# A change to a kernel

A Trainium2 kernel in raw Bass. Each change is traced through the code before it is run; then its result is given, and at the end why.

## The inputs

The reference program's inputs, by name, type and shape:

~~~text
x: float32 [3125, 128]
src: int32 [53125]
dst: int32 [53125]
edge_attr_4: float32 [53125, 4]
edge_type_64: int32 [53125]
L0_gnn_W_w: float32 [128, 128]
L0_gnn_W_b: float32 [128]
L0_gnn_a_w: float32 [4, 64]
L0_gnn_a_b: float32 [4]
L1_gnn_W: float32 [128, 128]
L2_gnn_agg_W: float32 [128, 128]
L2_gnn_agg_b: float32 [128]
L2_gnn_edge_W1: float32 [4, 128]
L2_gnn_edge_b1: float32 [128]
L2_gnn_edge_W2: float32 [128, 1]
L2_gnn_edge_b2: float32 [1]
L2_gnn_upd_W1: float32 [256, 128]
L2_gnn_upd_b1: float32 [128]
L2_gnn_upd_W2: float32 [128, 128]
L2_gnn_upd_b2: float32 [128]
L2_gnn_ln_g: float32 [128]
L2_gnn_ln_b: float32 [128]
L2_gnn_res_W: float32 [128, 128]
L3_gnn_W_self: float32 [128, 128]
L3_gnn_b_self: float32 [128]
L3_gnn_W_msg: float32 [128, 128]
L3_gnn_b_msg: float32 [128]
L3_gnn_rel_emb: float32 [64, 128]
~~~

## The kernel

This version passes the check below. Parts that the changes do not touch are left out, as marked.

~~~python
import concourse.bass as bass
from concourse import mybir
from contextlib import ExitStack
# ... lines 4 to 9 stand in the diff
AX = mybir.AxisListType.X
P = 128
F = 128
H = 4
FH = F // H
U = 4
ROW0 = F + H
KW = F + 2 * H
KB = 3
VW = ROW0 + 1
GW = 160
BT = 6
# ... lines 22 to 25 left out
NREL = 64
# ... lines 27 to 30 left out
SLOPE = 0.2
# ... lines 32 to 38 stand in the diff
RG = 3
RANK0 = 4096.0
def gnn_kernel(nc, ins, out):
    N = ins["x"].shape[0]
    E = ins["src"].shape[0]
    NB = -(-N // P)
    LASTR = N - (NB - 1) * P
    NN = NB * P
    GE = U * P
    NCH = -(-E // (16 * P)) * 16
    NG = NCH // U
    FULLP = E // GE
    REM = E - FULLP * GE
    CW = min(20, NCH)
    JN = NB + 1
    NT = NB * JN
    HT = JN // 2
    HW = HT * P
    NU = 2 * NB
    NBATCH = -(-NT // BT)
    BANKS = -(-NB // 4)
    BP = 4 * BANKS
# ... lines 61 to 63 left out
    NCK = -(-NB // ACH)
# ... lines 65 to 90 left out
    def even(q):
        n, more = divmod(NB, BANKS)
        b = n * q + min(q, more)
        return range(b, b + n + (q < more))
    def even_cols(q):
        return slice(even(q)[0] * P, (even(q)[-1] + 1) * P)
    def even_width(q):
        return len(even(q)) * P
    def even_spot(b):
        q = [q for q in range(BANKS) if b in even(q)][0]
        return 4 * q + b - even(q)[0]
    def even_need(i):
        return 1 + [q for q in range(BANKS) if blocks(i)[-1] in even(q)][0]
    def batch(k):
        return range(BT * k, min(BT * k + BT, NT))
# ... lines 106 to 117 left out
    CHUNKS = []
# ... lines 119 to 125 left out
    def at(x):
# ... lines 127 to 144 left out
    def even_nodes(q):
        return slice(even(q)[0], even(q)[-1] + 1)
# ... lines 147 to 157 left out
    tab = [nc.dram_tensor("tab0", (NN, ROW0), fp32, kind="Internal").ap()]
# ... lines 159 to 165 stand in the diff
    ctx = ExitStack()
    with ctx:
        def sb(name, shape, dt=fp32):
            return ctx.enter_context(nc.sbuf_tensor(name, shape, dt))
        def sem(name):
            return ctx.enter_context(nc.semaphore(name))
# ... lines 172 to 183 left out
        ring = sb("ring", [P, 16640], bf16)
        big = sb("big", [P, 12928])
        X = sb("X", [P, NB, F])
        XT = sb("XT", [P, NN])
# ... lines 188 to 202 left out
        comb = big[:, 8912:8912 + 5 * NCH // 2].bitcast(bf16).rearrange("p (k c) -> p k c", k=5)
        ewp = big[:, 9952:9952 + 3 * NCH // 2].bitcast(bf16).rearrange("p (k c) -> p k c", k=3)
# ... lines 205 to 218 left out
        NBC = NB * CW
# ... lines 220 to 226 left out
        Wp = ring[:, 6240:6240 + 2 * PAYS * NBC].rearrange("p (b w c k t) -> p b w c k t", w=2, c=CW, k=3, t=2)
# ... lines 228 to 231 left out
        IB = ring[:, 13740:13740 + NBC].rearrange("p (b c) -> p b c", c=CW)
        OH1 = 128 * 4
# ... lines 234 to 252 stand in the diff
        g_oh = vo[:, 280:280 + P]
        g_ohm = vo[:, 410:410 + P]
# ... lines 255 to 266 left out
        far_rows = XT[:, 1152 + NT:1152 + NT + FBUF * F].rearrange("p (r f) -> p r f", f=F)
        SLr2 = XT[:, 1152:1152 + NT].bitcast(bf16).rearrange("p (t d) -> p t d", d=2)
# ... lines 269 to 275 stand in the diff
        SS = vo[:, 2 * NCH:4 * NCH].bitcast(i32).rearrange("p (k c) -> p k c", k=2)
        TY = sb("TY", [P, NCH])
# ... lines 278 to 285 left out
        iotam = sb("iotam", [P, P])
        iotab = sb("iotab", [P, P], bf16)
        pcol = sb("pcol", [P, 1])
        pcolm = sb("pcolm", [P, 1])
        ident = sb("ident", [P, P])
# ... lines 291 to 295 left out
        zeros = sb("zeros", [1, 512], bf16)
# ... lines 297 to 303 stand in the diff
        cntb = sb("cntb", [P, NB])
# ... lines 305 to 339 left out
        S = sb("S", [4, U, P])
# ... lines 341 to 353 left out
        zz = sb("zz", [P, NB, H])
        wself = sb("wself", [P, NB, H])
# ... lines 356 to 380 left out
        PS = ctx.enter_context(nc.psum_tensor("PS", [P, 4096], fp32))
        def bank(i):
            return PS[:, 512 * i:512 * (i + 1)]
# ... lines 384 to 387 left out
        pool_consts = sem("pool_consts")
# ... lines 389 to 393 left out
        w_in = sem("w_in")
# ... lines 395 to 413 stand in the diff
        heads_ready = sem("heads_ready")
# ... lines 415 to 428 left out
        slots_cp = sem("slots_cp")
# ... lines 430 to 437 left out
        ext_ready = sem("ext_ready")
# ... lines 439 to 449 stand in the diff
        hots_dst = sem("hots_dst")
# ... lines 451 to 457 left out
        hots_wide = sem("hots_wide")
        cnt_ready = sem("cnt_ready")
        rc_tr = sem("rc_tr")
        rc_cp = sem("rc_cp")
# ... lines 462 to 473 left out
        pairs_ready = sem("pairs_ready")
# ... lines 475 to 489 stand in the diff
        mm2 = sem("mm2")
# ... lines 491 to 530 left out
        def norm_wait(eng, n, piece=2):
# ... lines 532 to 548 left out
        def gen_past(L):
            return sum(gen_total(n) for n in range(1, L))
# ... lines 551 to 557 stand in the diff
            return s % 2 == 0
        def widened(eng, s):
            acts = sum(1 for n in range(s + 1) if on_act(n))
            if acts:
                eng.wait_ge(wide_act, acts)
            if s + 1 - acts:
                eng.wait_ge(wide_dve, s + 1 - acts)
        def chunk_of(s):
# ... lines 566 to 579 stand in the diff
                sp.dma_start(edge_raw[r0:r1, k, :], ins[name][r0 * GE:r1 * GE].rearrange("(p j) -> p j", j=GE)).then_inc(edges_in, 16)
# ... lines 581 to 631 left out
            for h in range(RBUF, NU):
                if h >= 2 * RBUF:
                    sp.wait_ge(hots_src, 2 * (h - RBUF + 1))
# ... lines 635 to 637 left out
            with sp.If(general == 1):
# ... lines 639 to 656 stand in the diff
            for r in range(ABUF):
                sp.wait_ge(adj_io[r], adj_stored(r))
# ... lines 659 to 677 left out
# ... lines 678 to 688 stand in the diff
                        sp.wait_ge(g_step[1], gen_past(2) + gen_total(2))
                if n == 2 * NCK:
                    with sp.If(general == 1):
# ... lines 692 to 697 left out
# ... lines 698 to 704 stand in the diff
                    sp.dma_start(crel3[0:NREL, q % 2, 0:w], crel_d[q][:, 0:w]).then_inc(crel_io[q % 2], 16)
# ... lines 706 to 723 left out
        def _(pool):
            G = nc.gpsimd
# ... lines 726 to 730 left out
            G.memset(attr[MAIN:P, :], 0.0).then_inc(pool_consts, 1)
            pool.wait_ge(pool_consts, 1)
            G.memset(zeros[:, :], 0.0).then_inc(pool_consts, 1)
            G.memset(onesb[:, :], 1.0).then_inc(pool_consts, 1)
            G.memset(SLc[:, :, :, :], 0.0).then_inc(pool_consts, 1)
            G.memset(attrS[:, :, ATT:ATW], 1.0).then_inc(pool_consts, 1)
# ... lines 737 to 744 stand in the diff
                G.tensor_copy(Wp[:, b, 0, :, :, :], comb[:, 2:5, bass.ds(at, CW)].rearrange("p k c -> p c k").unsqueeze(3).to_broadcast([P, CW, 3, 2])).then_inc(win_cp, 1)
            pool.wait_ge(attr_tr, 4)
            G.tensor_copy(IN, iota_i[:, :].unsqueeze(2).to_broadcast([P, P, CW])).then_inc(pool_consts, 1)
            for h in range(2):
                cs = slice(16 * HALF[h][0], 16 * (HALF[h][-1] + 1))
                pool.wait_ge(ew_act, 3 * h + 2)
                G.tensor_tensor(ewr[:, cs], EW[:, cs], ewp[:, 0, cs], ALU.subtract).then_inc(ew_sub, 1)
                pool.wait_ge(ew_act, 3 * h + 3)
                pool.wait_ge(ew_sub, 2 * h + 1)
                G.tensor_tensor(ewp[:, 2, cs], ewr[:, cs], ewp[:, 1, cs], ALU.subtract).then_inc(ew_sub, 1)
# ... lines 755 to 763 stand in the diff
# ... lines 764 to 846 left out
        def _(act):
# ... lines 848 to 929 left out
            def slots_copy(b):
# ... lines 931 to 937 stand in the diff
# ... lines 938 to 945 left out
            def slots_twice(some):
                ts = slice(some[0] * JN, (some[-1] + 1) * JN)
                n = len(some) * JN
                act.wait_ge(slots_cp, some[-1] + 1)
                C.copy(SLr2[:, ts, :], SLr[:, 1, ts].unsqueeze(2).to_broadcast([P, n, 2])).then_inc(pairs_ready, 1)
# ... lines 951 to 956 stand in the diff
            for n in range(NSTEP):
# ... lines 958 to 970 left out
                for q in range(BANKS):
                    if n == row_step(q):
# ... lines 973 to 976 left out
                        C.copy(rowsb[0:m, q % 2, :, :], bankb(7)[0:m, 0:2 * P].rearrange("p (k l) -> p k l", k=2)).then_inc(row_cp, 1)
                if n == TWICE:
                    slots_twice(range(0, NB - 1))
# ... lines 980 to 986 stand in the diff
# ... lines 987 to 1036 left out
            def split(n, src, ready):
                for i in range(BANKS + 1):
                    if i < BANKS:
                        ready(i)
                        C.copy(XP[:, nodes(i), 0, :], src[:, nodes(i), :]).then_inc(xp_top, 1)
# ... lines 1042 to 1048 stand in the diff
            for h in range(2):
# ... lines 1050 to 1059 left out
            act.wait_ge(rc_tr, 1)
# ... lines 1061 to 1070 stand in the diff
                    s = q * NB + b
# ... lines 1072 to 1087 stand in the diff
            for i in range(BANKS):
# ... lines 1089 to 1188 left out
            for s in range(BANKS * NB):
# ... lines 1190 to 1192 left out
                if on_act(s):
                    to, raw = to_widen(act, s)
# ... lines 1195 to 1225 left out
        def _(dve):
            done = [0]
            V = nc.vector
            def link(instr):
                done[0] += 1
                instr.then_inc(dve_order, 1)
                dve.wait_ge(dve_order, done[0])
            def loose(instr):
                done[0] += 1
                instr.then_inc(dve_order, 1)
                return done[0]
# ... lines 1237 to 1250 left out
            link(V.tensor_copy(edge_f[0:NG, :, :], edge_raw[0:NG, :, :]))
            V.tensor_scalar(edge_f[0:NG, 2, :], edge_f[0:NG, 2, :], 0.0, float(NREL - 1), ALU.max, ALU.min).then_inc(edge_cast, 1)
# ... lines 1253 to 1259 stand in the diff
            loose(V.tensor_copy(m16[:, :], m16_i[:, :]))
            loose(V.tensor_copy(identb[:, :], ident[:, :]))
# ... lines 1262 to 1274 left out
            o.then_inc(base_ready, 1)
            dve.wait_ge(edge_cp, 2)
            link(V.tensor_copy(SI, SD[:, :, :]))
            link(V.tensor_single_scalar(SS, SI, 7, ALU.arith_shift_right))
# ... lines 1279 to 1285 stand in the diff
            for k, n in enumerate((48, 80, 96)):
                loose(V.tensor_scalar(psel[:, k:k + 1], pcol[:, :], float(n), None, ALU.is_lt))
# ... lines 1288 to 1318 left out
            def heads():
# ... lines 1320 to 1333 left out
                link(V.tensor_scalar(b0p[:, :], b0r[:, :], ident[0:3, 2:3], None, ALU.mult))
# ... lines 1335 to 1341 stand in the diff
            link(V.tensor_copy(we1c, We1))
# ... lines 1343 to 1354 left out
            for g in range(1, RGROUPS):
                rank_hots(g)
                ranks(g - 1)
                if g == 3:
# ... lines 1359 to 1365 stand in the diff
            link(V.tensor_scalar(ov[:, :, :], rank[:, :, :], float(P), None, ALU.is_ge))
            loose(V.scalar_tensor_tensor(lo[:, :, :], ov[:, :, :], -float(P), rank[:, :, :], ALU.mult, ALU.add))
# ... lines 1368 to 1377 left out
            def edge_hots(h, k, turn):
                dve.wait_ge(row_in[k][h % RBUF], 16 * ((turn * NU + h) // RBUF + 1))
                if h >= OBUF:
                    past = (h - OBUF + 1) * HT
                    dve.wait_ge(gathered_up, NT + near_until(past) if turn else past)
                raw = rows0 if turn == 0 and h < RBUF else rows
                V.tensor_scalar(ohT[:, k, h % OBUF, :], raw[:, k, h % RBUF, :], pcolm[:, 0:1], None, ALU.is_equal).then_inc(hots_src, 1)
            def dst_hots(k, turn):
# ... lines 1386 to 1391 stand in the diff
                                iotab[:, :].rearrange("p (h d) -> p h d", d=2).unsqueeze(1).to_broadcast([P, n, P // 2, 2]),
                                SLr2[:, t[0]:t[-1] + 1, :].unsqueeze(2).to_broadcast([P, n, P // 2, 2]), ALU.is_equal).then_inc(hots_dst, 1)
# ... lines 1394 to 1398 left out
            dve.wait_ge(pool_consts, 8)
            for b in range(NB):
                if b >= 2:
                    dve.wait_ge(place_done, b - 1)
                m = loose(V.tensor_tensor(ohj[:, b % 2, :, :].rearrange("p c (h t) -> p c h t", t=2), IJ2.unsqueeze(1).to_broadcast([P, CW, PJ, 2]),
# ... lines 1404 to 1410 stand in the diff
                                        Wp[:, b, half, :, :, :].unsqueeze(3).to_broadcast([P, CW, 3, PJ, 2]), ALU.mult)
# ... lines 1412 to 1430 left out
            loose(V.tensor_tensor(zz[:, :, :], sd[:, :, :], ss, ALU.add))
# ... lines 1432 to 1437 stand in the diff
            V.tensor_scalar(exq[:, :], ident[0:4 * H, 0:4 * H], exc[:, 0:1], None, ALU.mult).then_inc(ext_ready, 1)
# ... lines 1439 to 1443 left out
            link(V.tensor_reduce(exm[:, :], exs[:, :, :], AX, ALU.max))
# ... lines 1445 to 1451 stand in the diff
            V.tensor_copy(gen_i[:, :], gen_f[:, :]).then_inc(gen_ready, 1)
            def gathered(k, c0, c1):
# ... lines 1454 to 1655 left out
            def split(n, src):
# ... lines 1657 to 1659 left out
                for i in range(BANKS):
                    dve.wait_ge(xp_top, BANKS * n + i + 1)
                    V.tensor_tensor(AG[:, cols(i)].rearrange("p (b f) -> p b f", f=F), src[:, nodes(i), :], XP[:, nodes(i), 0, :], ALU.subtract).then_inc(xp_rest, 1)
                    if i:
# ... lines 1664 to 1684 stand in the diff
                if q:
# ... lines 1686 to 1701 stand in the diff
# ... lines 1702 to 1927 left out
            for s in range(BANKS * NB):
# ... lines 1929 to 1931 left out
                if not on_act(s):
                    to, raw = to_widen(dve, s)
# ... lines 1934 to 1964 left out
        def _(pe):
            T = nc.tensor
            pe.wait_ge(consts, 1)
            pe.wait_ge(edge_cast, 1)
            for k in (0, 1, 2):
# ... lines 1970 to 1976 stand in the diff
# ... lines 1977 to 1983 left out
            pe.wait_ge(base_ready, 1)
# ... lines 1985 to 1991 stand in the diff
# ... lines 1992 to 2013 left out
            def rank_sums(b):
# ... lines 2015 to 2018 left out
                to = bank(5 + b % 3)
# ... lines 2020 to 2081 left out
            def keys(i):
# ... lines 2083 to 2087 left out
                for k, b in enumerate(kgroup(i)):
                    to = bank(i % 4)[:, k * KW:(k + 1) * KW]
# ... lines 2090 to 2141 left out
            def gather0(k):
                if k >= 3:
                    pe.wait_ge(vals_ready, k - 2)
                for i, t in enumerate(batch(k)):
                    h, l = t // HT, t % HT
                    pe.wait_ge(hots_src, 2 * h + 2)
                    to = spot(k, i)
# ... lines 2149 to 2162 left out
            def node_extremes():
                pe.wait_ge(ext_ready, 1)
                pe.wait_ge(ew_act, 4)
                T.transpose(bank(4)[0:4 * H, 0:P], ext[:, :], ident[:, :]).then_inc(ext_tr, 1)
                pe.wait_ge(ext_ready, 2)
                T.matmul(bank(4)[:, 0:4 * H], ones[0:4 * H, :], exq[:, :], start=True, stop=True)
                T.matmul(bank(4)[:, 4 * H:4 * H + 1], ones[:, :], placed[:, :], start=True, stop=True).then_inc(ext_tr, 1)
# ... lines 2170 to 2177 stand in the diff
                pe.wait_ge(w_ready, k + 1)
                scatter0(k)
            def sums(L):
# ... lines 2181 to 2187 stand in the diff
                    o.then_inc(g_own, 1)
# ... lines 2189 to 2207 left out
            T.transpose(bank(7)[0:NB, 0:P], rc[:, :], ident[:, :]).then_inc(rc_tr, 1)
            def build(s):
                q, b = s // NB, s % NB
# ... lines 2211 to 2248 stand in the diff
                if b == 0 and q >= 2:
                    pe.wait_ge(ag_ready, q - 1)
                if q == 0:
                    pe.wait_ge(xp_rest, b // 4 + 1)
                pe.wait_ge(adjf_cp, s + 1)
                to = bank(3 + q % 2)
                for part, xs in enumerate((XH, XL)):
                    o = T.matmul(to[:, 0:w], xs[:, b, :], adjf[:, s % XBUF, 0:w], start=b == 0 and part == 0, stop=False, skip_group_check=True)
                o.then_inc(applied, 1)
                if b == NB - 1:
                    if q == 0:
                        pe.wait_ge(identr_ready, 1)
                    for d, blk in enumerate(even(q)):
                        for xs in (XH, XL):
                            o = T.matmul(to[:, d * P:(d + 1) * P], xs[:, blk, :], identr, start=False, stop=False, skip_group_check=True)
                    o.then_inc(acc, 1)
# ... lines 2265 to 2277 stand in the diff
# ... lines 2278 to 2284 left out
            def x_transposed(n):
                for i in range(BANKS):
                    if i in (0, QBANK, HBANK):
                        norm_wait(pe, 2 * n, piece_of(i))
                    for b in blocks(i):
                        o = T.transpose(PS[:, b * P:(b + 1) * P], X[:, b, :], ident[:, :])
# ... lines 2291 to 2299 stand in the diff
            dense(mm2, lambda i: xt_wait(pe, 1, i), [(XT, Wagg[:, :])])
            dense(xr, lambda i: pe.wait_ge(mm2_add, i + 1), [(XT, Wres[:, :])])
            for i in range(BANKS):
                pe.wait_ge(xr_add, i + 1)
                T.matmul(PS[:, cols(i)], Wu1[:, 0, :], XT[:, cols(i)], start=True, stop=True).then_inc(upx, 1)
# ... lines 2305 to 2307 left out
            def gather2(k):
# ... lines 2309 to 2315 left out
                for i, t in enumerate(near(k)):
                    h, l = t // HT, t % HT
                    pe.wait_ge(hots_src, 2 * NU + h + 1)
                    to = (k % 3) * 1024 + i * F
# ... lines 2320 to 2398 left out
            for s, (q, b) in enumerate(STEPS):
                w = even_width(q)
                to = bank(6 + q % 2)
# ... lines 2402 to 2462 left out
~~~

## The check

Each version is built for the chip and then run in the instruction-level simulator with its race detector on. The run must end, and the outputs must be finite and agree with the reference within bounds. A version can fail by a data race, a semaphore race, a deadlock, NaN or inf, wrong values, a read of memory that it has not written, or a refusal by the build. The simulator fills memory that was never written with NaN and refuses most reads of bytes that still belong to an earlier tile.

## Change 1, to the kernel above

~~~diff
--- before.py
+++ after.py
@@ -4,6 +4,7 @@
 fp32 = mybir.dt.float32
 bf16 = mybir.dt.bfloat16
 fp32r = mybir.dt.float32r
+u8 = mybir.dt.uint8
 i32 = mybir.dt.int32
 ALU = mybir.AluOpType
 ACT = mybir.ActivationFunctionType
@@ -32,7 +33,9 @@
 PAYS = 6
 RBUF = 2
 OBUF = 3
-ABUF = 6
+ABUF = 3
+HBUF = 4
+SBUF = 6
 XBUF = 4
 ACH = 5
 CBUF = 6
@@ -159,7 +162,8 @@
     tab += [nc.dram_tensor(f"tab{n}", (NN, F), fp32, kind="Internal").ap() for n in (1, 2, 3)]
     ndt = nc.dram_tensor("ndt", (NN, 2 * H), fp32, kind="Internal").ap()
     rows_d = nc.dram_tensor("rows_d", (2, NT * P), bf16, kind="Internal").ap()
-    adj_d = nc.dram_tensor("adj_d", (BANKS, P, NB, 4 * P), bf16, kind="Internal").ap()
+    adj_d = [nc.dram_tensor(f"adj_d{q}", (P, NB, even_width(q)), u8, kind="Internal").ap() for q in range(BANKS)]
+    hots_d = nc.dram_tensor("hots_d", (P, NB, JN, P), bf16, kind="Internal").ap()
     crel_d = nc.dram_tensor("crel_d", (BANKS, NREL, 4 * P), fp32, kind="Internal").ap()
     kept = nc.dram_tensor("kept", (3, P, NN), fp32, kind="Internal").ap()
     rc_d = nc.dram_tensor("rc_d", (1, NN), fp32, kind="Internal").ap()
@@ -234,19 +238,23 @@
         CT = NREL * 4
         far_row = ring[:, RBUF * HW:RBUF * HW + 2 * NT].bitcast(i32)
         far_sum = ring[:, RBUF * HW + 2 * NT:RBUF * HW + 4 * NT].bitcast(fp32)
-        ohs = ring[:, 0:3 * (2 * OH1 + CT)].rearrange("p (r n) -> p r n", r=3)
-        ohx = ring[:, 3840:3840 + 2 * (2 * OH1 + CT)].rearrange("p (r n) -> p r n", r=2)
-        adj = ring[:, 6400:6400 + ABUF * 4 * P].rearrange("p (r n) -> p r n", r=ABUF)
+        ohs = ring[:, 0:SBUF * (OH1 + CT)].rearrange("p (r n) -> p r n", r=SBUF)
+        ohx = ring[:, SBUF * (OH1 + CT):(SBUF + 2) * (OH1 + CT)].rearrange("p (r n) -> p r n", r=2)
+        adj = ring[:, 6400:6400 + ABUF * ACH * 2 * P].bitcast(u8).rearrange("p (r n) -> p r n", r=ABUF)
+        HC = 4 * ACH * P
+        hots_t1 = big[:, 0:HC + 4 * P].bitcast(bf16)
+        hots_xt = XT[:, 0:HC].bitcast(bf16)
+        hots_in = [v[:, i * HC:(i + 1) * HC].rearrange("p (d k n) -> p d k n", d=4, k=ACH) for v in (hots_t1, hots_xt) for i in range(2)]
+        hots_ex = hots_t1[:, 2 * HC:2 * HC + 2 * 4 * P].rearrange("p (r d n) -> p r d n", r=2, d=4)
         adjf = adjf_r[:, :].rearrange("p (r n) -> p r n", r=XBUF)
         identr = identr_r[:, :]
-        crel = ring[:, 9472:9472 + 4 * 4 * P].bitcast(fp32).rearrange("p (r n) -> p r n", r=2)
-        crelT = ring[:, 11520:11520 + 4 * CT].bitcast(fp32).rearrange("p (r n) -> p r n", r=2)
-        adj3 = ring[:, 0:3 * ACH * 4 * P].rearrange("p (r k n) -> p r k n", r=3, k=ACH)
+        crel = ring[:, 10240:10240 + 4 * 4 * P].bitcast(fp32).rearrange("p (r n) -> p r n", r=2)
+        adj3 = ring[:, 0:3 * ACH * 2 * P].bitcast(u8).rearrange("p (r n) -> p r n", r=3)
         crel3 = ring[:, 7680:7680 + 4 * 4 * P].bitcast(fp32).rearrange("p (r n) -> p r n", r=2)
         vo = sb("vo", [P, 3 * BT * (VW + P)])
         vals = vo[:, 0:3 * BT * VW].rearrange("p (r t k) -> p r t k", r=3, t=BT)
         ohd = vo[:, 3 * BT * VW:3 * BT * (VW + P)].rearrange("p (r t k) -> p r t k", r=3, t=BT)
-        adj3v = vo[:, 0:3 * ACH * 2 * P].bitcast(bf16).rearrange("p (r k n) -> p r k n", r=3, k=ACH)
+        adj3v = vo[:, 0:3 * ACH * P].bitcast(u8).rearrange("p (r n) -> p r n", r=3)
         PAY = vo[:, 0:PAYS * JN * CW].bitcast(bf16).rearrange("p (r c k j) -> p r c k j", r=2, k=PAYS, j=JN)
         g_row = vo[:, 0:ROW0]
         g_vals = vo[:, 140:140 + VW]
@@ -269,7 +277,6 @@
         ohb = XT[:, 0:1152].bitcast(bf16).rearrange("p (r t k) -> p r t k", r=3, t=BT)
         SLc = sb("SLc", [P, 3, JN, BP], bf16)
         SLr = sb("SLr", [P, 2, NT], bf16)
-        SLd = vo[:, 1700:1700 + JN * BP].bitcast(bf16).rearrange("p (j b t) -> p j b t", j=JN, t=2)
         EWS = sb("EWS", [P, NT])
         SD = sb("SD", [P, 2, NCH])
         SI = vo[:, 0:2 * NCH].bitcast(i32).rearrange("p (k c) -> p k c", k=2)
@@ -297,7 +304,7 @@
         IJ = sb("IJ", [P, JN], bf16)
         IJ2 = IJ[:, :].rearrange("p (h t) -> p h t", t=2)
         Zb = sb("Zb", [P, 63])
-        IN1 = sb("IN1", [P, P, 4], bf16)
+        IN1 = sb("IN1", [P, P + NREL, 4], bf16)
         thr = sb("thr", [P, NB])
         thr_i = sb("thr_i", [P, NB], i32)
         lt = sb("lt", [P, NB, U])
@@ -395,19 +402,15 @@
         e2_in = sem("e2_in")
         x_in = sem("x_in")
         edge_cast = sem("edge_cast")
-        base_cnt = sem("base_cnt")
         base_mm = sem("base_mm")
         base_ready = sem("base_ready")
         edge_tr = sem("edge_tr")
         edge_cp = sem("edge_cp")
-        fields_ready = sem("fields_ready")
         win_cp = sem("win_cp")
-        win_ew = sem("win_ew")
         attr_tr = sem("attr_tr")
         attr_cols = sem("attr_cols")
         part_act = sem("part_act")
         part_dve = sem("part_dve")
-        we1_mm = sem("we1_mm")
         we1_ready = sem("we1_ready")
         sg_ready = sem("sg_ready")
         lt_tr = sem("lt_tr")
@@ -439,11 +442,9 @@
         ext_tr = sem("ext_tr")
         sdp_ready = sem("sdp_ready")
         gen_ready = sem("gen_ready")
-        wself_in = sem("wself_in")
         wself_ready = sem("wself_ready")
         wk_ready = sem("wk_ready")
         own_done = sem("own_done")
-        ones_col = sem("ones_col")
         dve_order = sem("dve_order")
         row_in = [[sem(f"row_in{k}_{r}") for r in range(RBUF)] for k in range(2)]
         hots_src = sem("hots_src")
@@ -475,15 +476,16 @@
         ohs_ready = sem("ohs_ready")
         adj_mm = sem("adj_mm")
         rel_mm = sem("rel_mm")
-        adj_cp = sem("adj_cp")
+        adj_act = sem("adj_act")
+        adj_dve = sem("adj_dve")
+        hots_out = [sem(f"hots_out{n}") for n in range(3)]
+        hots_got = [sem(f"hots_got{n}") for n in range(HBUF)]
         adjf_cp = sem("adjf_cp")
         identr_ready = sem("identr_ready")
-        adj_io = [sem(f"adj_io{n}") for n in range(ABUF)]
+        adj_io = [sem(f"adj_io{n}") for n in range(CBUF)]
         applied = sem("applied")
         acc = sem("acc")
         crel_cp = sem("crel_cp")
-        crel_tr = sem("crel_tr")
-        crelT_cp = sem("crelT_cp")
         crel_io = [sem(f"crel_io{n}") for n in range(2)]
         ag_ready = sem("ag_ready")
         post = sem("post")
@@ -551,7 +553,34 @@
         def batch_end(k):
             return min(BT * (k + 1), NT)
         def adj_stored(r):
-            return 16 * len(range(r, BANKS * NB, ABUF))
+            return 16 * len(range(r, BANKS * NCK, ABUF)) if r < ABUF else 0
+        def hots_stored(r):
+            return 16 * len(range(r, NBATCH, 3))
+        def with_extra(q):
+            return (q - 1) * NCK + HBUF if q else 0
+        def hots_wait(eng, n):
+            extras = sum(1 for q in range(BANKS) if with_extra(q) <= n and (n - with_extra(q)) % HBUF == 0)
+            eng.wait_ge(hots_got[n % HBUF], 16 * (n // HBUF + 1 + extras))
+        def adj_bank(s):
+            return bank(7 if s % 4 == 3 else s % 4)
+        def by_dve(s):
+            return s % 5 in (1, 3)
+        def dve_copied(eng, s):
+            dves = sum(1 for n in range(s + 1) if by_dve(n))
+            if dves:
+                eng.wait_ge(adj_dve, dves)
+        def act_copied(eng, s):
+            acts = sum(1 for n in range(s + 1) if not by_dve(n))
+            if acts:
+                eng.wait_ge(adj_act, acts)
+        def adj_slot(s):
+            q, b = s // NB, s % NB
+            w = even_width(q)
+            return adj[:, (q * NCK + b // ACH) % ABUF, b % ACH * w:(b % ACH + 1) * w]
+        def adj_free(eng, s):
+            n = s // NB * NCK + s % NB // ACH
+            if n >= ABUF:
+                eng.wait_ge(adj_io[n % ABUF], 16 * (n // ABUF))
         def crel_stored(r):
             return 16 * len(range(r, BANKS, 2))
         def on_act(s):
@@ -566,14 +595,16 @@
             q, b = STEPS[s]
             return CHUNKS.index((q, b // ACH))
         def chunk(n):
-            return adj3[:, n % CBUF, :, :] if n % CBUF < 3 else adj3v[:, n % CBUF - 3, :, :]
+            v = adj3[:, n % CBUF, :] if n % CBUF < 3 else adj3v[:, n % CBUF - 3, :]
+            w = even_width(CHUNKS[n][0])
+            return v[:, 0:ACH * w].rearrange("p (k n) -> p k n", n=w)
         def to_widen(eng, s):
             n = chunk_of(s)
             eng.wait_ge(adj_io[n % CBUF], adj_stored(n % CBUF) + 16 * (n // CBUF + 1))
             eng.wait_ge(applied, NB * BANKS + max(0, s - XBUF + 1))
             q, b = STEPS[s]
             w = even_width(q)
-            return adjf[:, s % XBUF, 0:w], chunk(n)[:, b % ACH, 0:w]
+            return adjf[:, s % XBUF, 0:w], chunk(n)[:, b % ACH, :]
         @block.sync
         def _(sp):
             def edge_rows(name, k, r0, r1):
@@ -639,18 +670,45 @@
                 sp.dma_start(tab[0].rearrange("(b p) f -> p b f", p=P), T0[:, :, :]).then_inc(g_tab, 16)
                 sp.wait_ge(g_nodes, 1)
                 sp.dma_start(ndt.rearrange("(b p) f -> p b f", p=P), nodeE).then_inc(g_tab, 16)
+            def hots_load(n):
+                q, c = n // NCK, n % NCK
+                c0, c1 = c * ACH, min(c * ACH + ACH, NB)
+                sp.dma_start(hots_in[n % HBUF][:, 0:len(even(q)), 0:c1 - c0, :],
+                             hots_d[:, even_nodes(q), c0:c1, :]).then_inc(hots_got[n % HBUF], 16)
+            def extra_load(q):
+                sp.dma_start(hots_ex[:, q % 2, 0:len(even(q)), :], hots_d[:, even_nodes(q), NB, :]).then_inc(hots_got[with_extra(q) % HBUF], 16)
+            for r in range(3):
+                sp.wait_ge(hots_out[r], hots_stored(r))
+            extra_load(0)
+            hots_load(0)
+            hots_load(1)
             sp.wait_ge(rc_cp, 1)
             sp.dma_start(rc_d.rearrange("o (b p) -> (o b) p", p=P), crow[:, :]).then_inc(rc_out, 16)
             sp.wait_ge(rc_out, 16)
             sp.dma_start(rcB, rc_d.to_broadcast([P, NN])).then_inc(rc_out, 16)
-            for q in range(BANKS):
+            def rel_store(q):
                 w = even_width(q)
-                for b in range(NB):
-                    s = q * NB + b
-                    sp.wait_ge(adj_cp, s + 1)
-                    sp.dma_start(adj_d[q][:, b, 0:w], adj[:, s % ABUF, 0:w]).then_inc(adj_io[s % ABUF], 16)
                 sp.wait_ge(crel_cp, q + 1)
                 sp.dma_start(crel_d[q][:, 0:w], crel[0:NREL, q % 2, 0:w]).then_inc(crel_io[q % 2], 16)
+            for n in range(BANKS * NCK):
+                q, c = n // NCK, n % NCK
+                if n == 0:
+                    sp.wait_ge(hots_wide, NBATCH)
+                    hots_load(2)
+                    hots_load(3)
+                k0, k1 = c * ACH, min(c * ACH + ACH, NB)
+                dve_copied(sp, q * NB + k1 - 1)
+                act_copied(sp, q * NB + k1 - 1)
+                sp.dma_start(adj_d[q][:, k0:k1, :].rearrange("p k n -> p (k n)"),
+                             adj[:, n % ABUF, 0:(k1 - k0) * even_width(q)]).then_inc(adj_io[n % ABUF], 16)
+                sp.wait_ge(rel_mm, q * NB + k1)
+                if n + HBUF < BANKS * NCK:
+                    hots_load(n + HBUF)
+                if n + HBUF in [with_extra(i) for i in range(1, BANKS)]:
+                    extra_load(q + 1)
+                if c == 1 and q:
+                    rel_store(q - 1)
+            rel_store(BANKS - 1)
             with sp.If(general == 1):
                 norm_wait(sp, 1)
                 sp.dma_start(tab[1].rearrange("(b p) f -> p b f", p=P), X[:, :, :]).then_inc(g_tab, 16)
@@ -678,11 +736,10 @@
             for n, (q, i) in enumerate(CHUNKS):
                 w = even_width(q)
                 c0, c1 = i * ACH, min(i * ACH + ACH, NB)
-                if n == RBUF * HW // (ACH * 4 * P):
+                if n == RBUF * HW // (ACH * 2 * P):
                     sp.wait_ge(far_ready, len(far_tiles))
-                if n == 2 * RBUF * HW // (ACH * 4 * P):
+                if n == 3:
                     sp.wait_ge(gathered_up, NT + near_until(NT))
-                if n == 3:
                     sp.wait_ge(scattered, 2 * NT)
                     sp.wait_ge(ag_ready, 2 * BANKS)
                     with sp.If(general == 1):
@@ -698,7 +755,7 @@
                         sp.dma_start(tab[3].rearrange("(b p) f -> p b f", p=P), X[:, :, :]).then_inc(g_tab, 16)
                 if n >= CBUF:
                     widened(sp, last_step[CHUNKS[n - CBUF]])
-                sp.dma_start(chunk(n)[:, 0:c1 - c0, 0:w], adj_d[q][:, c0:c1, 0:w]).then_inc(adj_io[n % CBUF], 16)
+                sp.dma_start(chunk(n)[:, 0:c1 - c0, :], adj_d[q][:, c0:c1, :]).then_inc(adj_io[n % CBUF], 16)
                 if c1 == NB:
                     if q >= 2:
                         sp.wait_ge(acc, BANKS + q - 1)
@@ -737,8 +794,7 @@
             pool.wait_ge(iotas, 4)
             G.tensor_copy(IJ[:, :], iota_i[:, 1:JN + 1]).then_inc(pool_consts, 1)
             G.tensor_copy(IB, iota_i[:, 1:NB + 1].unsqueeze(2).to_broadcast([P, NB, CW])).then_inc(pool_consts, 1)
-            pool.wait_ge(base_ready, 1)
-            pool.wait_ge(fields_ready, 1)
+            pool.wait_ge(base_ready, 2)
             for b in range(NB):
                 at = pool.value_load(cbi[0:1, b:b + 1], min_val=0, max_val=NCH - CW)
                 G.tensor_copy(Wk[:, b, :, :], comb[:, 0:2, bass.ds(at, CW)])
@@ -755,9 +811,9 @@
                 pool.wait_ge(ew_sub, 2 * h + 2)
                 for b in (range(0, EARLY), range(EARLY, NB))[h]:
                     at = pool.value_load(cbi[0:1, b:b + 1], min_val=0, max_val=NCH - CW)
-                    G.tensor_copy(Wp[:, b, 1, :, :, :], ewp[:, :, bass.ds(at, CW)].rearrange("p k c -> p c k").unsqueeze(3).to_broadcast([P, CW, 3, 2])).then_inc(win_ew, 1)
+                    G.tensor_copy(Wp[:, b, 1, :, :, :], ewp[:, :, bass.ds(at, CW)].rearrange("p k c -> p c k").unsqueeze(3).to_broadcast([P, CW, 3, 2])).then_inc(win_cp, 1)
             pool.wait_ge(place_done, NB)
-            G.memset(vals[:, :, :, ROW0:VW], 1.0).then_inc(ones_col, 1)
+            G.memset(vals[:, :, :, ROW0:VW], 1.0).then_inc(pool_consts, 1)
             general = general_of(pool)
             def sums_gather(L):
                 wide = ROW0 if L == 0 else F
@@ -931,7 +987,7 @@
                 act.wait_ge(place_done, b + 1)
                 v = bank(5 + b % 2)[:, 0:3 * JN].rearrange("p (k j) -> p k j", j=JN)
                 C.copy(SLr[:, :, b * JN:(b + 1) * JN], v[:, 0:2, :])
-                C.copy(SLc[:, :, :, even_spot(b)], v).then_inc(slots_cp, 1)
+                C.copy(SLc[:, 0:3:2, :, even_spot(b)], v[:, 0:3:2, :]).then_inc(slots_cp, 1)
             def key_part(part, i):
                 act.wait_ge(mm0, key_at[part, i])
                 b = kgroup(i)
@@ -951,6 +1007,9 @@
             def hots_widened(k, turn):
                 n = len(batch(k))
                 act.wait_ge(hots_dst, turn * NBATCH + k + 1)
+                if turn == 0:
+                    t = batch(k)
+                    act.dma_start(hots_d.rearrange("p b j n -> p (b j) n")[:, t[0]:t[-1] + 1, :], ohb[:, k % 3, 0:n, :]).then_inc(hots_out[k % 3], 16)
                 if k >= 3:
                     act.wait_ge(scattered, turn * NT + batch_end(k - 3))
                 C.copy(ohd[:, k % 3, 0:n, :], ohb[:, k % 3, 0:n, :]).then_inc(hots_wide, 1)
@@ -980,7 +1039,7 @@
             slots_twice(range(NB - 1, NB))
             act.wait_ge(place_done, NB)
             hots_widened(0, 0)
-            act.wait_ge(wself_in, 1)
+            act.wait_ge(sdp_ready, 2)
             C.activation(wself[:, :, :], wself[:, :, :], ACT.Exp, bias=negc[:, 0:1]).then_inc(wself_ready, 1)
             def own_values(k):
                 each = -(-NB * H // NBATCH)
@@ -1042,7 +1101,7 @@
                     if i:
                         act.wait_ge(xp_rest, BANKS * n + i)
                         C.copy(XP[:, nodes(i - 1), 1, :], AG[:, cols(i - 1)].rearrange("p (b f) -> p b f", f=F)).then_inc(xp_mid, 1)
-            C.copy(SLd, SLc[:, 1, :, :].unsqueeze(3).to_broadcast([P, JN, BP, 2])).then_inc(pairs_ready, 1)
+            C.copy(SLc[:, 1, :, :], SLc[:, 0, :, :]).then_inc(pairs_ready, 1)
             def round_rows(n, i):
                 norm_wait(act, n, piece_of(i))
                 C.copy(XH[:, nodes(i), :], X[:, nodes(i), :]).then_inc(xp_top, 1)
@@ -1061,10 +1120,10 @@
             C.copy(crow[:, :], bank(7)[0:NB, 0:P]).then_inc(rc_cp, 1)
             def rel_rows(q):
                 w = even_width(q)
-                act.wait_ge(crel_tr, q + 1)
+                act.wait_ge(rel_mm, (q + 1) * NB)
                 if q >= 2:
                     act.wait_ge(crel_io[q % 2], 16 * (q // 2))
-                C.copy(crel[0:NREL, q % 2, 0:w], bank(7)[0:NREL, 0:w]).then_inc(crel_cp, 1)
+                C.copy(crel[0:NREL, q % 2, 0:w], bank(5 + q % 2)[0:NREL, 0:w]).then_inc(crel_cp, 1)
             for q in range(BANKS):
                 w = even_width(q)
                 for b in range(NB):
@@ -1072,16 +1131,15 @@
                     act.wait_ge(adj_mm, s + 1)
                     if s >= XBUF:
                         act.wait_ge(applied, s - XBUF + 1)
-                    C.copy(adjf[:, s % XBUF, 0:w], bank(s % 3)[:, 0:w]).then_inc(adjf_cp, 1)
-                    if s >= ABUF:
-                        act.wait_ge(adj_io[s % ABUF], 16 * (s // ABUF))
-                    C.copy(adj[:, s % ABUF, 0:w], bank(s % 3)[:, 0:w]).then_inc(adj_cp, 1)
+                        dve_copied(act, s - XBUF)
+                    C.copy(adjf[:, s % XBUF, 0:w], adj_bank(s)[:, 0:w]).then_inc(adjf_cp, 1)
+                    if not by_dve(s):
+                        adj_free(act, s)
+                        C.copy(adj_slot(s), adj_bank(s)[:, 0:w]).then_inc(adj_act, 1)
                     if q == 0 and b % 2 == 0 and HBANK - 1 + b // 2 < BANKS:
                         round_rows(1, HBANK - 1 + b // 2)
-                    if q and b == 4:
+                    if q and b == 2:
                         rel_rows(q - 1)
-                act.wait_ge(rel_mm, (q + 1) * NB)
-                C.copy(crelT[:, q % 2, 0:w // 2], bank(5 + q % 2)[:, 0:w // 2]).then_inc(crelT_cp, 1)
             rel_rows(BANKS - 1)
             normalise(2, X)
             copy_xt(1)
@@ -1253,7 +1311,7 @@
             firsts = edge_f[0:NG, 1, :].rearrange("p (u j) -> p u j", u=U)[:, :, 0]
             link(V.tensor_tensor(lt[0:NG, :, :], firsts.unsqueeze(1).to_broadcast([NG, NB, U]),
                                  thr[0:NG, :].unsqueeze(2).to_broadcast([NG, NB, U]), ALU.is_lt))
-            V.tensor_reduce(cntb[0:NG, :], lt[0:NG, :, :], AX, ALU.add).then_inc(base_cnt, 1)
+            V.tensor_reduce(cntb[0:NG, :], lt[0:NG, :, :], AX, ALU.add).then_inc(edge_cast, 1)
             loose(V.memset(S[:, :, :], 0.0))
             loose(V.memset(S1[:, :], 0.0))
             loose(V.memset(eps[:, :], LN_EPS))
@@ -1279,7 +1337,7 @@
             link(V.tensor_scalar(comb[:, 0:2, :], SS, 1.0, None, ALU.add))
             loose(V.scalar_tensor_tensor(comb[:, 2:4, :], comb[:, 0:2, :], -float(P), SD[:, :, :], ALU.mult, ALU.add))
             dve.wait_ge(edge_cp, 3)
-            V.tensor_scalar(comb[:, 4, :], TY[:, :], -float(NREL), None, ALU.add).then_inc(fields_ready, 1)
+            V.tensor_scalar(comb[:, 4, :], TY[:, :], -float(NREL), None, ALU.add).then_inc(base_ready, 1)
             loose(V.tensor_scalar(TRI[:, :], iota[:, :], pcol[:, 0:1], 1.0, ALU.is_gt, ALU.mult))
             loose(V.tensor_scalar(iotam[:, :], iota[:, :], -float(P), None, ALU.add))
             loose(V.tensor_scalar(pcolm[:, :], pcol[:, :], -float(P), None, ALU.add))
@@ -1335,7 +1393,7 @@
                 link(V.scalar_tensor_tensor(b0p[:, :], b0h[:, 1, :], ident[0:3, 1:2], b0p[:, :], ALU.mult, ALU.add))
                 V.scalar_tensor_tensor(b0p[:, :], b0h[:, 0, :], ident[0:3, 0:1], b0p[:, :], ALU.mult, ALU.add).then_inc(heads_ready, 1)
             rank_hots(0)
-            dve.wait_ge(we1_mm, 1)
+            dve.wait_ge(base_mm, 2)
             link(V.tensor_copy(We1, bank(4)))
             link(V.tensor_copy(we1a, We1))
             link(V.tensor_tensor(We1, We1, we1a, ALU.subtract))
@@ -1359,7 +1417,8 @@
                     heads()
                 if g == 4:
                     loose(V.tensor_copy(iotab[:, :], iotam[:, :]))
-                    loose(V.tensor_copy(IN1[:, :, :], iotam[:, :].unsqueeze(2).to_broadcast([P, P, 4])))
+                    loose(V.tensor_copy(IN1[:, 0:P, :], iotam[:, :].unsqueeze(2).to_broadcast([P, P, 4])))
+                    loose(V.tensor_copy(IN1[:, P:P + NREL, :], iotam[:, P - NREL:P].unsqueeze(2).to_broadcast([P, NREL, 4])))
             ranks(RGROUPS - 1)
             dve.wait_ge(rank_done, NB)
             link(V.tensor_scalar(rank[:, :, :], rank[:, :, :], -RANK0, None, ALU.add))
@@ -1386,6 +1445,8 @@
                 n = len(batch(k))
                 if k >= 3:
                     dve.wait_ge(hots_wide, turn * NBATCH + k - 2)
+                    if turn == 0:
+                        dve.wait_ge(hots_out[k % 3], 16 * (k // 3))
                 t = batch(k)
                 dve.wait_ge(pairs_ready, 4 if turn else 1 + (t[-1] >= (NB - 1) * JN))
                 V.tensor_tensor(ohb[:, k % 3, 0:n, :].rearrange("p t (h d) -> p t h d", d=2),
@@ -1404,7 +1465,7 @@
                                           jr2[:, b, :, :].unsqueeze(2).to_broadcast([P, CW, PJ, 2]), ALU.is_equal))
                 loose(V.tensor_tensor(LO[:, b % 2, :, :], IN, lo[:, b, :].unsqueeze(1).to_broadcast([P, P, CW]), ALU.is_equal))
                 dve.wait_ge(dve_order, m)
-                dve.wait_ge(win_ew, b + 1)
+                dve.wait_ge(win_cp, NB + b + 1)
                 for half in range(2):
                     o = V.tensor_tensor(PAY[:, b % 2, :, 3 * half:3 * half + 3, :].rearrange("p c k (h t) -> p c k h t", t=2),
                                         ohj[:, b % 2, :, :].rearrange("p c (h t) -> p c h t", t=2).unsqueeze(2).to_broadcast([P, CW, 3, PJ, 2]),
@@ -1432,6 +1493,8 @@
             slot_weights(NB - 1)
             full = big[:, 5200:5200 + NT]
             link(V.tensor_scalar(full, SLr[:, 0, :], 0.0, None, ALU.is_lt))
+            more = full.rearrange("p (b j) -> p b j", j=JN)[:, :, NB]
+            link(V.tensor_scalar(more, more, ident[:, P - 1:P], None, ALU.is_gt))
             V.tensor_reduce(placed[:, :], full, AX, ALU.add).then_inc(ext_ready, 1)
             dve.wait_ge(ext_tr, 1)
             link(V.tensor_reduce(exc[:, :], bank(4)[0:4 * H, 0:P], AX, ALU.max))
@@ -1445,7 +1508,7 @@
             loose(V.tensor_tensor(okr[:, :], exm[:, 0:1], exm[:, 1:2], ALU.add))
             link(V.scalar_tensor_tensor(cmax[:, :], exm[:, 0:1], SLOPE, exm[:, 0:1], ALU.mult, ALU.max))
             link(V.tensor_scalar(negc[:, :], cmax[:, :], -1.0, None, ALU.mult))
-            V.scalar_tensor_tensor(wself[:, :, :], zz[:, :, :], SLOPE, zz[:, :, :], ALU.mult, ALU.max).then_inc(wself_in, 1)
+            V.scalar_tensor_tensor(wself[:, :, :], zz[:, :, :], SLOPE, zz[:, :, :], ALU.mult, ALU.max).then_inc(sdp_ready, 1)
             link(V.scalar_tensor_tensor(oke[:, :], okr[:, :], SAFE_RANGE, oke[:, :], ALU.is_le, ALU.mult))
             link(V.scalar_tensor_tensor(oke[:, :], cmax[:, :], -SAFE_RANGE, oke[:, :], ALU.is_ge, ALU.mult))
             link(V.tensor_scalar(gen_f[:, :], oke[0:1, :], -1.0, 1.0, ALU.mult, ALU.add))
@@ -1664,21 +1727,19 @@
                         low(i - 1)
                 low(BANKS - 1)
             def set_hots(q, j, buf):
-                d = SLc[:, :, j, 4 * q:4 * q + 4]
-                V.tensor_tensor(buf[:, 0:OH1].rearrange("p (n b) -> p n b", b=4), IN1[:, :, :],
-                                d[:, 0, :].unsqueeze(1).to_broadcast([P, P, 4]), ALU.is_equal)
-                n = len(even(q))
-                V.tensor_tensor(buf[:, OH1:OH1 + n * P].rearrange("p (b n t) -> p b n t", b=n, t=2),
-                                iotab[:, :].rearrange("p (n t) -> p n t", t=2).unsqueeze(1).to_broadcast([P, n, P // 2, 2]),
-                                SLd[:, j, 4 * q:4 * q + n, :].unsqueeze(2).to_broadcast([P, n, P // 2, 2]), ALU.is_equal)
-                V.tensor_tensor(buf[:, 2 * OH1:2 * OH1 + CT].rearrange("p (n b) -> p n b", b=4), IN1[:, P - NREL:P, :],
-                                d[:, 2, :].unsqueeze(1).to_broadcast([P, NREL, 4]), ALU.is_equal).then_inc(ohs_ready, 1)
+                V.tensor_tensor(buf.rearrange("p (k n b) -> p k n b", k=3, b=4), IN1[:, :, :].rearrange("p (k n) b -> p k n b", k=3),
+                                SLc[:, :, j, 4 * q:4 * q + 4].unsqueeze(2).to_broadcast([P, 3, NREL, 4]), ALU.is_equal).then_inc(ohs_ready, 1)
             dve.wait_ge(pairs_ready, 3)
             normalise(1, X)
             V.tensor_copy(identr, ident[:, :]).then_inc(identr_ready, 1)
             def sums_out1(q):
                 dve.wait_ge(acc, q + 1)
                 V.tensor_copy(AG[:, even_cols(q)], bank(3 + q % 2)[:, 0:even_width(q)]).then_inc(ag_ready, 1)
+            def adj_copy(s):
+                if by_dve(s):
+                    dve.wait_ge(adjf_cp, s + 1)
+                    adj_free(dve, s)
+                    V.tensor_copy(adj_slot(s), adjf[:, s % XBUF, 0:even_width(s // NB)].bitcast(fp32)).then_inc(adj_dve, 1)
             for q in range(BANKS):
                 if q >= 2:
                     dve.wait_ge(rel_mm, (q - 1) * NB)
@@ -1686,16 +1747,20 @@
                     set_hots(q, NB, ohx[:, q % 2, :])
                 for b in range(NB):
                     s = q * NB + b
-                    if s >= 3:
-                        dve.wait_ge(rel_mm, s - 2)
-                    set_hots(q, b, ohs[:, s % 3, :])
+                    if s >= SBUF:
+                        dve.wait_ge(rel_mm, s - SBUF + 1)
+                    set_hots(q, b, ohs[:, s % SBUF, :])
+                    if s >= 4:
+                        adj_copy(s - 4)
                     if q == 0:
                         for i in range(BANKS):
                             if b == min(1 + i, NB - 1):
                                 dve.wait_ge(xp_top, i + 1)
                                 V.tensor_tensor(XL[:, nodes(i), :], X[:, nodes(i), :], XH[:, nodes(i), :].bitcast(fp32), ALU.subtract).then_inc(xp_rest, 1)
-                    if q and b == 4:
+                    if q and b == 5:
                         sums_out1(q - 1)
+            for s in range(BANKS * NB - 4, BANKS * NB):
+                adj_copy(s)
             sums_out1(BANKS - 1)
             with dve.If(general == 1):
                 sums(1)
@@ -1970,7 +2035,7 @@
                 for u in range(U):
                     o = T.transpose(bank(5 + k)[:, u * NG:(u + 1) * NG], edge_f[0:NG, k, u * P:(u + 1) * P], ident[0:NG, 0:NG])
                 o.then_inc(edge_tr, 1)
-            pe.wait_ge(base_cnt, 1)
+            pe.wait_ge(edge_cast, 2)
             T.matmul(bank(4)[0:1, 0:NB], ones[0:NG, 0:1], cntb[0:NG, :], start=True, stop=True).then_inc(base_mm, 1)
             pe.wait_ge(attr_in, 16 * (len(ROWS) + (REM > 0)))
             pe.wait_ge(pool_consts, 1)
@@ -1985,7 +2050,7 @@
             for u in range(U):
                 T.matmul(bank(4)[:, u * F:(u + 1) * F], S[:, u, :], eW1[:, :], start=True, stop=False)
                 o = T.matmul(bank(4)[:, u * F:(u + 1) * F], S1[:, :], eb1[:, :], start=False, stop=True)
-            o.then_inc(we1_mm, 1)
+            o.then_inc(base_mm, 1)
             def attr_transposed(i):
                 if i >= 2:
                     pe.wait_ge(ar_cp, i - 1)
@@ -2170,8 +2235,8 @@
             gather0(0)
             gather0(1)
             node_extremes()
-            pe.wait_ge(ones_col, 1)
-            pe.wait_ge(wself_in, 1)
+            pe.wait_ge(pool_consts, 9)
+            pe.wait_ge(sdp_ready, 2)
             for k in range(NBATCH):
                 if k + 2 < NBATCH:
                     gather0(k + 2)
@@ -2181,7 +2246,7 @@
                 kind, K, past = min(L, 1), gen_own(L), gen_past(L)
                 if L == 1:
                     pe.wait_ge(ag_ready, BANKS)
-                    pe.wait_ge(crelT_cp, BANKS)
+                    pe.wait_ge(crel_cp, BANKS)
                     pe.wait_ge(rc_cp, 1)
                     for b in range(NB):
                         o = T.transpose(PS[:, b * P:(b + 1) * P], X[:, b, :], ident[:, :])
@@ -2211,38 +2276,38 @@
                 if b == 0:
                     pe.wait_ge(ohs_ready, q * JN + 2)
                     if q >= 2:
-                        pe.wait_ge(crelT_cp, q - 1)
-                    T.matmul(bank(5 + q % 2)[:, 0:even_width(q) // 2], zeros[0:1, 0:P], zeros[0:1, 0:even_width(q) // 2],
+                        pe.wait_ge(crel_cp, q - 1)
+                    T.matmul(bank(5 + q % 2)[0:NREL, 0:even_width(q)], zeros[0:1, 0:NREL], zeros[0:1, 0:even_width(q)],
                              start=True, stop=False, skip_group_check=True)
                 pe.wait_ge(ohs_ready, q * JN + b + 2)
-                if s >= 3:
-                    pe.wait_ge(adj_cp, s - 2)
+                if s == 3:
+                    pe.wait_ge(rc_cp, 1)
+                if s >= 4:
+                    pe.wait_ge(adjf_cp, s - 3)
+                    act_copied(pe, s - 4)
+                c = q * NCK + b // ACH
+                if b % ACH == 0:
+                    hots_wait(pe, c)
                 both = even(q)
-                def hots(buf, d):
-                    return (buf[:, 0:OH1].rearrange("p (n b) -> p n b", b=4)[:, :, d], buf[:, OH1 + d * P:OH1 + (d + 1) * P],
-                            buf[:, 2 * OH1:2 * OH1 + CT].rearrange("p (n b) -> p n b", b=4)[:, :, d])
+                def hots(buf, to, d):
+                    return (buf[:, 0:OH1].rearrange("p (n b) -> p n b", b=4)[:, :, d], to[:, d, :],
+                            buf[:, OH1:OH1 + CT].rearrange("p (n b) -> p n b", b=4)[:, :, d])
+                usual = (ohs[:, s % SBUF, :], hots_in[c % HBUF][:, :, b % ACH, :])
+                extra = (ohx[:, q % 2, :], hots_ex[:, q % 2, :, :])
                 for d, blk in enumerate(both):
-                    s1, d1, _ = hots(ohs[:, s % 3, :], d)
-                    o = T.matmul(bank(s % 3)[:, d * P:(d + 1) * P], s1, d1, start=True, stop=blk != b)
+                    s1, d1, _ = hots(*usual, d)
+                    o = T.matmul(adj_bank(s)[:, d * P:(d + 1) * P], s1, d1, start=True, stop=blk != b)
                     if blk == b:
-                        s1, d1, _ = hots(ohx[:, q % 2, :], d)
-                        o = T.matmul(bank(s % 3)[:, d * P:(d + 1) * P], s1, d1, start=False, stop=True)
+                        s1, d1, _ = hots(*extra, d)
+                        o = T.matmul(adj_bank(s)[:, d * P:(d + 1) * P], s1, d1, start=False, stop=True)
                 o.then_inc(adj_mm, 1)
                 for d, blk in enumerate(both):
-                    _, d1, r1 = hots(ohs[:, s % 3, :], d)
-                    o = T.matmul(bank(5 + q % 2)[:, d * NREL:(d + 1) * NREL], d1, r1, start=False, stop=False, skip_group_check=True)
+                    _, d1, r1 = hots(*usual, d)
+                    o = T.matmul(bank(5 + q % 2)[0:NREL, d * P:(d + 1) * P], r1, d1, start=False, stop=False, skip_group_check=True)
                     if b == 0:
-                        _, d1, r1 = hots(ohx[:, q % 2, :], d)
-                        o = T.matmul(bank(5 + q % 2)[:, d * NREL:(d + 1) * NREL], d1, r1, start=False, stop=False, skip_group_check=True)
+                        _, d1, r1 = hots(*extra, d)
+                        o = T.matmul(bank(5 + q % 2)[0:NREL, d * P:(d + 1) * P], r1, d1, start=False, stop=False, skip_group_check=True)
                 o.then_inc(rel_mm, 1)
-            def rel_turned(q):
-                pe.wait_ge(crelT_cp, q + 1)
-                pe.wait_ge(rc_cp, 1)
-                if q:
-                    pe.wait_ge(crel_cp, q)
-                for d in range(len(even(q))):
-                    o = T.transpose(bank(7)[0:NREL, d * P:(d + 1) * P], crelT[:, q % 2, d * NREL:(d + 1) * NREL], ident[:, :])
-                o.then_inc(crel_tr, 1)
             def apply1(s):
                 q, b = s // NB, s % NB
                 w = even_width(q)
@@ -2265,13 +2330,13 @@
             NS = BANKS * NB
             build(0)
             build(1)
-            for s in range(NS):
-                if s + 2 < NS:
-                    build(s + 2)
-                apply1(s)
-                if s >= NB and s % NB == 3:
-                    rel_turned(s // NB - 1)
-            rel_turned(BANKS - 1)
+            for s in range(0, NS, 2):
+                for n in (s + 2, s + 3):
+                    if n < NS:
+                        build(n)
+                for n in (s, s + 1):
+                    if n < NS:
+                        apply1(n)
             with pe.If(general == 1):
                 sums(1)
             def dense(dst_sem, wait, terms):
@@ -2291,9 +2356,10 @@
                     o.then_inc(xt_tr, 1)
             def sums1_wait(i):
                 pe.wait_ge(ag_ready, (even_need(i) if i < 3 else BANKS))
-                if i >= 5:
-                    pe.wait_ge(crelT_cp, BANKS)
+                if i == 5:
+                    pe.wait_ge(crel_cp, BANKS)
                 if i == 0:
+                    act_copied(pe, NS - 1)
                     pe.wait_ge(rc_cp, 1)
             dense(post, sums1_wait, [(AG, W1[:, :])])
             x_transposed(1)
~~~

### Trace

1. Hunks in order.
 - Constants and dtype: `u8`; `ABUF` 3, `HBUF` 4, `SBUF` 6.
 - DRAM: `adj_d` becomes a `u8` list; `hots_d` is new.
 - Views: `ohs`, `ohx`, `adj`, `crel`, `adj3`, `adj3v` move; `hots_in`, `hots_ex` lie on `big[0:3072]` and `XT[0:2560]`; `SLd`, `crelT` go; `IN1` grows.
 - Semaphores: nine merged or dropped; `adj_act`, `adj_dve`, `hots_out`, `hots_got` added.
 - Helpers: `hots_wait`, `adj_bank`, `by_dve`, `adj_slot`, `adj_free`, `chunk`.
 - SP: hots loads, chunked stores, reload gates.
 - Pool: waits and counts merged.
 - ACT: `slots_copy`, hots store, `SLc` copy, `rel_rows`, adjacency copies.
 - DVE: `IN1`, `placed`, `set_hots`, `adj_copy`.
 - PE: hots operands, rel direct, build pairs, final waits.

2. Sizes. `HT = JN // 2` with `NU = 2 * NB` needs an even JN. `Wp` from 6240 with 12·NBC elements must stop before `IB` at 13740, so NBC ≤ 625. With CW = 20, NB = 31 fits: JN 32, NT 992, NBATCH 166, BANKS 8 (four blocks each, the last three), NCK 7 with a last chunk of one. These values are used below.

3. Ring. `ohs` is 6·768 = 4608, `ohx` ends at 6144, `adj` is 6400 to 10240, and `crel` ends at 12288, below the old end of 12544. One `adj` slot is 2560 bytes = 5·512. `hots_t1` has 6144 bf16 = 2·2560 + 1024, and `hots_xt` 5120. All fit. `IN1` grows by 512 bytes per partition; the total cannot be formed.

4. Semaphore count. Removed: `base_cnt`, `fields_ready`, `win_ew`, `we1_mm`, `wself_in`, `ones_col`, `adj_cp`, `crel_tr`, `crelT_cp`, nine. Added: 2 + 3 + 4 = nine. `adj_io` stays at six. Even.

5. Merged counts. `pool_consts` is raised by attr, zeros, onesb, SLc, attrS, IJ, IB, IN: eight, agreeing with `dve.wait_ge(pool_consts, 8)`; the `vals` memset is the ninth. `win_cp` gets NB, then NB, from Pool in loop order, and DVE waits `NB + b + 1`. `edge_cast` 2 and `base_ready` 2 follow DVE order, `base_mm` 2 follows PE order. `sdp_ready` 2 needs one earlier increment, which is left out.

6. Does `set_hots` still give the old one-hots? 768 columns split as k=3, n=64, b=4. k=0 and 1 take `IN1[0:128]`, and k=2 takes the copy of `iotam[P-NREL:P]`. So `SLc` 0 and 1 must both be source. `slots_copy` writes planes 0 and 2, and `C.copy(SLc[:, 1, :, :], SLc[:, 0, :, :])` fills plane 1 before `pairs_ready` 3, which DVE awaits. The copy follows `slots_twice(range(NB - 1, NB))`, which waited `slots_cp` NB. Closed, save for unseen readers of plane 1.

7. `hots_d`. Tile t = b·JN + j, so `hots_d[:, even_nodes(q), c0:c1, :]` is destination block by source index, the same pair that `SLd` gave; the extra is j = NB. Can `ohb` be rewritten under its store? For k ≥ 3 DVE waits `hots_out[k % 3]` at 16·(k//3): k=3 needs 16, k=165 needs 880. One store is in flight per semaphore. SP waits 896, 880, 880 before any load. The Trainium skill's DMA page says only the full count means landed, and each wait is a full count.

8. `hots_got`. n=0: `extra_load(0)` and `hots_load(0)` share semaphore 0 and the wait is 16·2 = 32. n=4: loads 0 and 4, extras 0 and 1, wait 64. n=11: loads 3, 7, 11 and extra 2 give 64; the formula gives 16·(3+1) = 64. Could a later increment satisfy an earlier wait? Load n+4 is issued after `rel_mm` covers chunk n, which PE reached after its own wait. The same wait protects the slot from overwrite. `hots_ex[q % 2]` is reloaded after chunk 0 of q−1, when q−2 is over.

9. `XT` overlay. Slots 2 and 3 cover `ohb` and `SLr2`. SP waits `hots_wide` NBATCH, hence every `dst_hots` and widening, and had the stores' counts. Turn 1 waits `pairs_ready` 4, one past the printed three; that refill is left out. `copy_xt(1)` follows `rel_rows(BANKS - 1)`, which waits for all `rel_mm`. For `big[0:3072]`, loads 0 and 1 and extra 0 wait only for `hots_out`; the last scatters may be unfinished. Which tensor lies there is left out. The name `hots_t1` and `T0` being the layer-0 table suggest a different tensor, but no printed line proves it.

10. PSUM. `adj_bank` gives 0, 1, 2, 7, then 0. Bank 7 is first used at s=3, after `rc_cp`. From s=4 PE waits `adjf_cp` s−3 and `act_copied(s-4)`; only ACT reads these banks, as DVE copies from `adjf` in SBUF. Rel uses 5 and 6: the zero matmul starts 64 partitions × w, later matmuls use the same partitions, and `crel_cp` q−1 frees the bank. At the end `act_copied(pe, NS - 1)` and `crel_cp` BANKS stand before `dense` reuses them.

11. `adjf` and `adj`. ACT waits `applied` and `dve_copied(s-4)` before rewriting `adjf`. `adj_free` at chunk 3 waits `adj_io[0]` ≥ 16, and at chunk 55 waits `adj_io[1]` ≥ 288, the 18 earlier stores. SP waits both engines' copies before storing. Counts up to 256 would overflow `u8`: the `more` line drops partition 127 of the extra column from `placed`, so a tile that full no longer reaches the full count.

12. Deadlock? PE at even s builds s+2, s+3, then applies s, s+1. Build s+3 needs ACT through s−1, which needs `applied` s−4, already issued, and DVE copy s−5. `set_hots(s+3)` follows `adj_copy(s-2)`, which needs `adjf_cp` s−1, available from earlier builds. DVE `sums_out1(q-1)` at b=5 needs apply 31q−1, whose iteration builds at most 31q+2, already fed. ACT's `rel_rows` at b=2 needs `rel_mm` 31q. SP's `rel_store(q-1)` at c=1 follows that. For q=0, DVE at b=8 waits `xp_top` 8; with HBANK 4 ACT gives it at step 8, for which `set_hots(8)` and `adj_copy(3)` are earlier. A smaller HBANK would already have blocked the old order, which also needed `set_hots` of that step. No cycle.

13. Reload. `adj_stored` is 0 for slots 3 to 5, as no store used them. Chunks 0 to 2 now end at 3840, below `far_row` at 4096, so the far gate at n=3 is early enough; `crel3` comes at n=6. Old chunk 0 already covered 0 to 2560, touching both row slots (0 to 2048 and 2048 to 4096) before either gate, so the row reads were over there. `chunk` and `adj_d[q]` shapes agree.

14. Operands. ACT casts PSUM fp32 to SBUF `u8`, DVE casts SBUF to SBUF, and DMAs keep one dtype on HWDGE queues. `r1` is 64 strided columns and `d1` 128, giving [64, 128], legal in one bank.

15. Weighing. No printed line gives a fault. The riskiest access is `hots_load(0)` into `big[0:3072]`, whose former owner is unseen; next is the 512 bytes of `IN1`. Of the visible ones, the riskiest is the reuse of `hots_in`, closed by `sp.wait_ge(rel_mm, q * NB + k1)`. A pass is the forecast; if not, a data race on `big` is the most likely failure.

Verdict before the run: it passes the check (chance of passing: 70 in 100).

### Result

The version passed the check. It also gave the right result on a Trainium2 chip.

## Why change 1 passed

A near version failed with a data race:

~~~text
PsumBankConflict: PSUM bank conflict (core 0): PE WRITE(PS) and the earlier Activation READ(PS) both use PSUM bank 2, partitions 0-31, and nothing orders them: the earlier instruction is Activation instruction #1035 and engine PE is only synchronized with Activation instructions through #1034.
Prior Instruction I-5186 : ACT TensorCopy wait:S[adj_io1]>=176 out=[dt.uint8@ring_set+16896:[[33280, 128], [1, 384]]] in=[dt.float32@PS_set+1024:[[4096, 128], [1, 384]]]  update:S[adj_act]++1
[cut]
~~~

From that version to this one:

~~~diff
--- before.py
+++ after.py
@@ -2360,4 +2360,5 @@
                     pe.wait_ge(crel_cp, BANKS)
                 if i == 0:
+                    act_copied(pe, NS - 1)
                     pe.wait_ge(rc_cp, 1)
             dense(post, sums1_wait, [(AG, W1[:, :])])
~~~

The weakest point is the handover of the PSUM banks from the adjacency copies to `dense(post, sums1_wait, [(AG, W1[:, :])])`. ACT reads each bank twice: first into `adjf` (`adjf_cp`), then, when `by_dve(s)` is false, into the `u8` slot (`adj_act`). PE's last `apply1` waits only for `adjf_cp`.

The near version's message fits the last step. A wait of 176 on `adj_io1` is 16·11, so chunk 34. With `BANKS * NCK` = 35, NB is 25 and the last s is 174. It uses bank 174 % 4 = 2, and 174 % 5 = 4 leaves it to ACT. Its slot byte is 12800 + 2560 + 4·384 = 16896, as printed. PE was synchronized through ACT #1034, likely that step's `adjf` copy, while the reader was #1035. The PE write is not named further; likely it is the `dense` matmul into bank 2, since the `crel_cp` wait comes only at `i == 5`.

`act_copied(pe, NS - 1)` waits for all 105 ACT copies before `i == 0`. In the old kernel, `rel_turned(BANKS - 1)` waited for `crelT_cp`, which ACT raised after its last `adj` copy.

The deciding rule, order two engines per PSUM bank and 32-partition quadrant, is in the Trainium skill's PSUM page and in the message.

The trace in hindsight. The forecast was right. Step 10 decided it, with "act_copied(pe, NS - 1)" before `dense`, though step 15 ranked other accesses as riskier.

Step 2 took a wrong size: NB = 31 is within its bound, but "These values are used below" rests on a guess. The message gives NB 25, so JN 26, NT 650, NBATCH 109, BANKS 7, NCK 5.

Step 7's "896, 880, 880" is 592, 576, 576, and its "k=165 needs 880" does not exist; the last is k=108, at 576. Step 8's n=11 example is false: with NCK 5, extra 2 shares semaphore 1 with load 9, which waits 64, and n=11 waits 48. Step 11's "chunk 55" does not exist; the last is 34, at 176.

Step 13's "below `far_row` at 4096" and "far gate at n=3" are false: `far_row` starts at 3328, chunk 2 overlaps it, and the gate falls at n == 2, which covers it. Its row slots are 0 to 1664 and 1664 to 3328, both still touched by old chunk 0, and its "n=6" for `crel3` would be n=4 if the chunks run bank by bank. Step 12's "31q" is 25q, and its "b=8 waits `xp_top` 8" is false: with BANKS 7 the last such wait is `xp_top` 7 at b=7. The order it argues is the same.

Step 9's doubt about `big` and step 12's HBANK rested on left-out lines; the simulator run reported no race or deadlock there.

To carry over. When a change drops a stage whose wait also covered an engine's last reads of PSUM, check that the next PE writer of those banks has a wait that covers the final read, for example on the final reader's own semaphore or on one that a later copy of the same engine raises, and not only a wait for an earlier copy of the same bank.
